# A change to a kernel

A Trainium2 kernel in raw Bass. Each change is traced through the code before it is run; then its result is given, and at the end why.

## The inputs

The reference program's inputs, by name, type and shape:

~~~text
L0_attn_x: float32 [2, 512, 256]
L0_attn_qkv_w: float32 [3072, 256]
L0_attn_qkv_b: float32 [3072]
L0_attn_out_w: float32 [256, 2048]
L0_attn_out_b: float32 [256]
L0_attn_sinks: float32 [32]
L0_ffn_ln1_w: float32 [256]
L0_ffn_wq: float32 [256, 2048]
L0_ffn_wk: float32 [256, 512]
L0_ffn_wv: float32 [256, 512]
L0_ffn_wo: float32 [2048, 256]
L0_ffn_ln2_w: float32 [256]
L0_ffn_gate_w: float32 [256, 8]
L0_ffn_w1: float32 [8, 256, 1024]
L0_ffn_w2: float32 [8, 1024, 256]
L0_ffn_w3: float32 [8, 256, 1024]
L0_c: float32 [2, 256]
L0_wmod: float32 [256, 1536]
~~~

## The kernel

This version passes the check below. Parts that the changes do not touch are left out, as marked.

~~~python
from contextlib import ExitStack
import concourse.bass as bass
from concourse import mybir
F32 = mybir.dt.float32
F32R = mybir.dt.float32r
U32 = mybir.dt.uint32
I32 = mybir.dt.int32
ALU = mybir.AluOpType
ACT = mybir.ActivationFunctionType
P = 128
BATCH, SEQ, D = 2, 512, 256
NT = BATCH * SEQ // P
TB = SEQ // P
KC = D // P
HD = 64
HALF = HD // 2
NKV, QM = 8, 4
HQ = QM * HD
# ... lines 19 to 26 left out
MAXT = ((MAXP + 1) * TP + XT * P + P - 1) // P - 2
# ... lines 28 to 33 left out
SEGU = NKV * TB
NU = 4 * SEGU
QUAD = 4 * TB
NQUAD = NU // QUAD
NG = NU // TB
def windowed(u):
    return u < 2 * SEGU
def keys(u):
    return min(u % TB + 1, 2) if windowed(u) else u % TB + 1
def first_key(u):
    return u % TB - keys(u) + 1
KT = [0]
for _u in range(NU):
# ... lines 47 to 52 stand in the diff
        return ("k", quad + 1, m - 6) if quad + 1 < NQUAD else None
    for first, part in ((0, 2), (3, 3), (9, 4), (12, 5)):
        if m in (first, first + 1):
# ... lines 56 to 68 stand in the diff
    yield from (("q", 1, i) for i in range(2))
def by_scalar(item):
    kind, index, _ = item
# ... lines 72 to 76 left out
ITEM, HIGH, PAIR, OUT = {}, {}, {}, []
def count_items():
    every = list(prologue_items())
# ... lines 80 to 86 stand in the diff
        high += by_scalar(item)
        HIGH[item] = high
        if item[0] in "qk" and item[2] == 1:
# ... lines 90 to 101 stand in the diff
    kd = nc.dram_tensor("kd", (2, P, 4, SEQ), F32, kind="Internal").ap()
    ctx = ExitStack()
    with ctx:
# ... lines 105 to 109 left out
        def sem(name):
            return ctx.enter_context(nc.semaphore(name))
        N_CONST = 12
        idn = sb("idn", [P, P])
        sink_b = sb("sink_b", [P, NKV * QM])
# ... lines 115 to 121 left out
        hb = sb("hb", [P, TB, D])
        hTh = sb("hTh", [P, KC, NT * P], F32R)
        hTl = sb("hTl", [P, KC, NT * P], F32R)
# ... lines 125 to 146 left out
        nmax = sb_att("nmax", [P, 4, QM])
        sums = sb_att("sums", [P, 4, QM])
        esin = sb_att("esin", [P, 4, QM])
# ... lines 150 to 152 left out
        wqraw = sb_att("wqraw", [P, KC, HQ])
        wkvraw = sb_att("wkvraw", [P, KC, 4 * HD])
        woraw = sb_att("woraw", [P, 2 * D])
        wqh = sb_att("wqh", [P, 2, KC, HQ], F32R)
        wql = sb_att("wql", [P, 2, KC, HQ], F32R)
        wkvh = sb_att("wkvh", [P, 2, KC, 4 * HD], F32R)
        wkvl = sb_att("wkvl", [P, 2, KC, 4 * HD], F32R)
        woh = sb_att("woh", [P, 2, 2 * D], F32R)
# ... lines 161 to 163 left out
        st = sb_att("st", [P, 2, 2, SEQ], F32R)
        tmp = sb_att("tmp", [P, 4, SEQ])
# ... lines 166 to 169 left out
        rdenx = sb_att("rdenx", [P, QM * HD])
        rS = sb_att("rS", [P, 2, 2 * P])
# ... lines 172 to 240 left out
        psO = bank("psO")
        psP = bank("psP")
# ... lines 243 to 248 left out
        ld_wq = sem("ld_wq")
        ld_wkv = sem("ld_wkv")
        ld_wo = sem("ld_wo")
        ld_q = sem("ld_q")
        ld_kt = sem("ld_kt")
        st_out = sem("st_out_of_stage")
# ... lines 255 to 270 left out
        v_h = sem("v_h")
        v_htl = sem("v_htl")
        v_pj = sem("v_pj")
        v_k0 = sem("v_k0")
        v_max = sem("v_max")
# ... lines 276 to 292 left out
        a_pj = sem("a_pj")
        a_exp = sem("a_exp")
        a_es = sem("a_es")
# ... lines 296 to 298 left out
        g_seq = sem("g_seq")
# ... lines 300 to 314 stand in the diff
        s_mod = sem("s_mod")
        s_trig = sem("s_trig")
        s_pj = sem("s_pj")
# ... lines 318 to 320 left out
        s_Y = sem("s_Y")
        s_rx = sem("s_rx")
        a_rx = sem("a_rx")
# ... lines 324 to 344 left out
        def wait(eng, signal, value):
            if value > 0:
                eng.wait_ge(signal, value)
        def apart(eng):
            eng.nop(nofuse=True)
# ... lines 350 to 358 left out
        def _(sp):
            def load_wq(g):
                wait(sp, g_wq, g)
                w = (w_attn if g < NG // 2 else w_ffn)[g % NKV].rearrange("p (k c) -> p k c", k=KC)
                for k in range(KC):
                    for r in range(2):
                        dst = wqraw[:, k, r * P:(r + 1) * P]
                        if g < NG // 2:
                            src = w[:, k, 0:HQ].rearrange("p (h r d) -> p h r d", h=QM, r=2)[:, :, r, :]
                            dst = dst.rearrange("p (h d) -> p h d", h=QM)
                        else:
                            src = w[:, k, r * P:(r + 1) * P]
                        sp.dma_start(dst, src).then_inc(ld_wq, 16)
# ... lines 372 to 383 left out
            def load_wo(g):
                wait(sp, g_wo, g)
                sp.dma_start(woraw[:, :], (wo_attn if g < NG // 2 else wo_ffn)[g % NKV]).then_inc(ld_wo, 16)
            def store_q(g):
                if g < NG // 2:
                    sp.wait_ge(g_pl, 2 * TURN["q", g])
                else:
                    sp.wait_ge(v_pj, ITEM["q", g, 1])
                wait(sp, ld_q, 64 * (g - 1))
                sp.dma_start(qd[g % 2], st[:, :, :, :].bitcast(F32).rearrange("p c r n -> p (c r) n")).then_inc(st_out, 16)
# ... lines 394 to 465 left out
            load_wq(1)
            store_q(0)
# ... lines 468 to 503 stand in the diff
            sp.wait_ge(v_slot, 1)
# ... lines 505 to 511 left out
        def _(pool):
            G = nc.gpsimd
            GA, GB = modb[:, :, 2 * D:3 * D], modb[:, :, 5 * D:6 * D]
# ... lines 515 to 520 left out
            def gate_rows(m, piece):
                if piece == 0:
                    link(G.tensor_scalar(gsign, m, 0.0, 2.0, ALU.is_ge, ALU.mult))
                elif piece == 1:
                    link(G.tensor_scalar(gsign, gsign, 1.0, None, ALU.subtract))
                elif piece == 2:
                    link(G.tensor_tensor(m, m, gsign, ALU.mult))
                elif piece == 3:
# ... lines 529 to 585 stand in the diff
                G.tensor_tensor(ol[:, u % 2, :], oS[:, u % 2, :], oh[:, u % 2, :], ALU.subtract).then_inc(g_ol, 1)
            def spread(u):
                pool.wait_ge(v_rden, u + 1)
                wait(pool, s_rx, u)
                apart(pool)
                G.tensor_copy(rdenx[:, :].rearrange("p (h d) -> p h d", h=QM),
                              rden[:, u % 4, :].unsqueeze(2).broadcast_to([P, QM, HD])).then_inc(g_rx, 1)
            def residual(t):
                pool.wait_ge(v_ye, t + 1)
                apart(pool)
# ... lines 596 to 655 stand in the diff
            for t in range(NT):
# ... lines 657 to 670 left out
        def _(pe):
            mm = nc.tensor.matmul
            turn = nc.tensor.transpose
# ... lines 674 to 682 left out
            def turn_trig():
                pe.wait_ge(ld_k, 16 * (N_CONST + 16))
                for i in range(2):
                    pe.wait_ge(a_trig, i + 1)
# ... lines 687 to 701 stand in the diff
                    for w, a in ((wqh, hTh), (wqh, hTl), (wql, hTh)):
# ... lines 703 to 713 stand in the diff
                    for w, a in ((wkvh, hTh), (wkvh, hTl), (wkvl, hTh)):
# ... lines 715 to 725 stand in the diff
                if bias and quad == 0 and t == 0:
# ... lines 727 to 733 left out
                if bias:
# ... lines 735 to 755 stand in the diff
                g = u // TB
                if j == 0 and u % TB == 0:
                    pe.wait_ge(ld_q, 64 * (g + 1))
                    pe.wait_ge(ld_kt, 64 * min(g + 1, NG // 2) + 32 * max(g + 1 - NG // 2, 0))
# ... lines 760 to 766 left out
            def turn_probs(u, k):
                kt = KT[u] + k + 1
                if k == 0:
                    pe.wait_ge(a_exp, QM * (u + 1))
                wait(pe, v_pl, kt - 2)
                for j in range(QM):
                    last = turn(psX[kt % 2][:, j * P:(j + 1) * P], probs(u, j)[:, k * P:(k + 1) * P], idn[:, :])
# ... lines 774 to 783 stand in the diff
                if k == 0:
                    wait(pe, v_os, u)
                    if u % QUAD < TB:
                        pe.wait_ge(v_pj, ITEM["v", u // QUAD, u % TB])
# ... lines 788 to 799 left out
            def out_project(u):
# ... lines 801 to 808 left out
                for i in range(2):
                    for a, w in ((oh, woh), (ol, woh), (oh, wol)):
                        last = mm(psY[t // 2][:, t % 2 * D:(t % 2 + 1) * D], a[:, u % 2, i * P:(i + 1) * P],
                                  w[:, g % 2, i * D:(i + 1) * D], start=(first and n == 0),
                                  stop=(g % NKV == NKV - 1 and n == 5), skip_group_check=True)
# ... lines 814 to 884 stand in the diff
                project_k(0, i)
            for t in range(TB):
                project_v(0, t)
            for n in range(2, 3 * BATCH):
# ... lines 889 to 895 stand in the diff
                    step_causal(u)
            def logits(t):
                n = 0
                for k in range(KC):
                    for a in (hTh, hTl):
                        n += 1
                        last = mm(psS[0][:, t * 2 * NE:(t + 1) * 2 * NE], a[:, k, t * P:(t + 1) * P], gw[:, k, :],
# ... lines 903 to 909 stand in the diff
            for t in range(TB, NT):
                pe.wait_ge(v_h, 4 * TB + t + 1)
                wait(pe, v_pl, KT[NU])
# ... lines 913 to 991 left out
        def _(act):
            copy = lambda o, i: nc.scalar.activation(o, i, ACT.Copy)
# ... lines 994 to 997 left out
            def high(item):
# ... lines 999 to 1006 stand in the diff
                    if index == 0 and part == 0:
# ... lines 1008 to 1014 left out
            def exp_head(u, j):
                act.wait_ge(v_max, QM * u + j + 1)
                if j == 0:
                    wait(act, v_rden, u - 3)
                pj = probs(u, j)
# ... lines 1020 to 1026 stand in the diff
                kt = KT[u] + k + 1
                act.wait_ge(s_X, kt)
                wait(act, s_PV, kt - 2)
                copy(pTh[:, kt % 2, :], psX[kt % 2][:, :]).then_inc(a_ph, 1)
# ... lines 1031 to 1037 stand in the diff
                copy(oh[:, u % 2, :], oS[:, u % 2, :]).then_inc(a_oh, 1)
            squared = [0]
# ... lines 1040 to 1053 left out
            def between(u):
# ... lines 1055 to 1072 left out
                    if r == 9:
                        root(5, b)
# ... lines 1075 to 1132 stand in the diff
            for j in range(4):
                for r in range(2):
# ... lines 1135 to 1138 left out
            act.wait_ge(ld_k, 16 * (N_CONST + 16))
            for i, src in ((0, costok), (1, sintok)):
# ... lines 1141 to 1148 stand in the diff
            act.wait_ge(v_seq, 1)
            copy(biasv[0:33, :], biasraw).then_inc(a_bias, 1)
            act.wait_ge(g_zero, 1)
            act.wait_ge(v_k0, 2)
# ... lines 1153 to 1160 stand in the diff
                else:
                    step_causal(u)
# ... lines 1163 to 1220 left out
        def _(dve):
# ... lines 1222 to 1231 left out
            SA, CA, GA, SB, CB, GB = (modb[:, :, i * D:(i + 1) * D] for i in range(6))
# ... lines 1233 to 1249 left out
            def rope(pair, part):
                kind, index = pair
# ... lines 1252 to 1264 left out
                ins.then_inc(v_pj, 1)
            def low(item):
# ... lines 1267 to 1275 stand in the diff
                    V.tensor_tensor(lo, psP[:, 0:4 * HD].rearrange("p (g d) -> p g d", g=4), hi, ALU.subtract).then_inc(v_pj, 1)
                else:
                    V.tensor_tensor(st[:, 1, part, :], psP[:, :], st[:, 0, part, :], ALU.subtract).then_inc(v_pj, 1)
            def take(item):
                if by_scalar(item):
                    low(item)
                else:
                    rope(item[:2], item[2])
            def mask_max(u, j):
                h = QM * u + j
                n = keys(u) * P
                dve.wait_ge(s_S, h + 1)
                if j == 0 and u >= TB:
                    dve.wait_ge(s_X, KT[u - TB + 1])
# ... lines 1290 to 1295 stand in the diff
                if windowed(u):
                    dve.wait_ge(a_es, u + 1)
                    V.tensor_tensor(den[:, u % 4, :], sums[:, u % 4, :], esink[:, u % 4, :], ALU.add).then_inc(v_den, 1)
                    dve.wait_ge(v_den, u + 1)
                    d = den
                V.reciprocal(rden[:, u % 4, :], d[:, u % 4, :]).then_inc(v_rden, 1)
            def probs_lo(u, k):
                kt = KT[u] + k + 1
                dve.wait_ge(a_ph, kt)
                V.tensor_tensor(pTl[:, kt % 2, :], psX[kt % 2][:, :], pTh[:, kt % 2, :], ALU.subtract).then_inc(v_pl, 1)
            def scale_out(u):
                dve.wait_ge(s_PV, KT[u + 1])
                wait(dve, g_ol, u - 1)
                dve.wait_ge(a_rx, u + 1)
                V.tensor_tensor(oS[:, u % 2, :], psO[:, 0:2 * P], rS[:, u % 2, :], ALU.mult).then_inc(v_os, 1)
            def take_y(n):
# ... lines 1312 to 1314 left out
                src = psY[t // 2][:, t % 2 * D:(t % 2 + 1) * D]
# ... lines 1316 to 1358 left out
            def expert_features(t):
# ... lines 1360 to 1414 stand in the diff
            for row in (0, 32):
# ... lines 1416 to 1430 left out
            link(V.tensor_scalar(CA, CA, 1.0, None, ALU.add))
# ... lines 1432 to 1440 stand in the diff
            rope(("q", 0), 1)
# ... lines 1442 to 1593 left out
    low = half * math.log(icl / (beta * 2 * math.pi)) / math.log(theta)
    high = half * math.log(icl / (alpha * 2 * math.pi)) / math.log(theta)
# ... lines 1596 to 1606 left out
    before = np.where(j <= i, NEG, 0.0)
# ... lines 1608 to 1612 left out
def kernel(L0_attn_x, L0_attn_qkv_w, L0_attn_qkv_b, L0_attn_out_w, L0_attn_out_b, L0_attn_sinks,
# ... lines 1614 to 1625 left out
    nq, nk = NKV * HQ, NKV * HD
# ... lines 1627 to 1652 left out
    for name, a in ins.items():
        arrays[f"in_{name}"] = np.ascontiguousarray(a)
        args.append(nc.dram_tensor(f"in_{name}", a.shape, mybir.dt.from_np(a.dtype), kind="ExternalInput").ap())
    for name in ("xg", "yg"):
        args.append(nc.dram_tensor(name, ((MAXT + 2) * P, D), F32, kind="Internal").ap())
# ... lines 1658 to 1661 left out
~~~

## The check

Each version is built for the chip and then run in the instruction-level simulator with its race detector on. The run must end, and the outputs must be finite and agree with the reference within bounds. A version can fail by a data race, a semaphore race, a deadlock, NaN or inf, wrong values, a read of memory that it has not written, or a refusal by the build. The simulator fills memory that was never written with NaN and refuses most reads of bytes that still belong to an earlier tile. The race detector takes semaphore waits and drains, with what follows from them, as order. Queue order serves between TensorE's matmuls and transposes, except in the row-tile case below; on another engine it does not order a compute instruction's write after an earlier compute instruction's read, whatever the distance. It also counts as data races, when nothing orders them, two engines on one PSUM bank and 32-partition quadrant, reads included; two matmuls from different row tiles of one tiling mode into one bank and quadrant; and two Pool instructions in which different Q7 cores both read or both write the same 16 partitions, the cores being counted from each operand's start partition. A wait on an engine's compute instruction covers its earlier compute instructions. Most reads of SBUF or PSUM bytes last written under another tensor's name are refused, padding included.

## Change 1, to the kernel above

~~~diff
--- before.py
+++ after.py
@@ -47,6 +47,8 @@
     KT.append(KT[-1] + keys(_u))
 def ahead(u):
     quad, m = divmod(u, QUAD)
+    if u % SEGU in (15, 18):
+        return ("f", 2 * (u // SEGU + 1) + (u % SEGU == 18), 0)
     if m in (5, 8, 11, 14):
         return ("v", quad + 1, m // 3 - 1) if quad + 1 < NQUAD else None
     if m in (6, 7):
@@ -56,13 +58,8 @@
             g = 4 * quad + part
             return ("q", g, m - first) if g < NG else None
     return None
-def turned(u):
-    seg, r = divmod(u, SEGU)
-    if r not in (14, 15):
-        return ()
-    return tuple(TB * (seg + 1) + 2 * (r - 14) + i for i in range(2))
 def prologue_items():
-    yield from (("f", t, 0) for t in range(TB))
+    yield from (("f", n, 0) for n in range(2))
     yield from (("q", 0, i) for i in range(2))
     yield from (("k", 0, i) for i in range(2))
     yield from (("v", 0, t) for t in range(TB))
@@ -80,7 +77,6 @@
     for u in range(NU):
         if ahead(u):
             every.append(ahead(u))
-        every += [("f", n, 0) for n in turned(u)]
     high = 0
     for p, item in enumerate(every):
         ITEM[item] = p + 1
@@ -90,12 +86,10 @@
             PAIR[item[:2]] = len(PAIR)
             OUT.append((OUT[-1] if OUT else 0) + (0 if item[:2] == ("k", 0) else 16))
 count_items()
-BANKED = []
-for _u in range(NU):
-    _n = BANKED[-1] if BANKED else sum(1 for _ in prologue_items())
-    BANKED.append(_n + (1 if ahead(_u) else 0) + len(turned(_u)))
 WPAIRS = [k for k in PAIR if not by_scalar((k[0], k[1], 0)) and k != ("k", 0)]
 TURN = {k: n + 1 for n, k in enumerate(WPAIRS)}
+def turns(u):
+    return 0 <= u < NU and ahead(u) is not None and ahead(u)[2] == 1 and ahead(u)[:2] in TURN
 def build(nc, x, w_attn, wo_attn, b_attn, outb, sinks, w_ffn, wo_ffn, ln1, ln2, gate, w_moe,
           cT, wmod, rope_cos, rope_sin, mask_win, mask_causal, ident, expert_ids, before, xg, yg, out):
     qd = nc.dram_tensor("qd", (2, P, 4, SEQ), F32, kind="Internal").ap()
@@ -300,15 +294,15 @@
         g_zero = sem("g_zero")
         g_pad = sem("g_pad")
         g_x = sem("g_x")
-        g_wqh = sem("g_wqh")
+        a_wqh = sem("a_wqh")
         g_wq = sem("g_wq")
-        g_wkvh = sem("g_wkvh")
+        a_wkvh = sem("a_wkvh")
         g_wkv = sem("g_wkv")
-        g_woh = sem("g_woh")
+        a_woh = sem("a_woh")
         g_wo = sem("g_wo")
-        g_es = sem("g_es")
+        v_es = sem("v_es")
         g_pa = sem("g_pa")
-        g_ph = sem("g_ph")
+        a_rh = sem("a_rh")
         g_pl = sem("g_pl")
         g_ol = sem("g_ol")
         g_rx = sem("g_rx")
@@ -468,36 +462,100 @@
             place_q(0)
             store_k(0)
             place_k(0)
-            load_wo(1)
             load_wq(2)
             load_wkv(1, 0)
             store_q(1)
             place_q(1)
             load_wq(3)
-            def step(u):
+            load_wkv(1, 1)
+            def place(g):
+                place_k(g)
+                place_q(g)
+            def step_window(u):
                 quad, m = divmod(u, QUAD)
-                g = u // TB
-                for at, part in ((3, 2), (5, 3), (12, 4), (15, 5)):
-                    if m == at and 4 * quad + part < NG:
-                        store_q(4 * quad + part)
-                if m % TB == 0 and g + 1 < NG:
-                    place_k(g + 1)
-                    if g >= 1:
+                g = 4 * quad
+                if m == 0:
+                    if quad:
+                        store_q(g + 1)
+                        place_k(g + 1)
                         place_q(g + 1)
-                if m == 1 and quad + 1 < NQUAD:
-                    load_wkv(quad + 1, 1)
-                for at, part in ((2, 4), (5, 5), (11, 6), (14, 7)):
-                    if m == at and 4 * quad + part < NG:
-                        load_wq(4 * quad + part)
-                if m == 3 and quad + 2 < NQUAD:
+                    else:
+                        place_k(1)
+                if m == 2:
+                    load_wq(g + 4)
+                if m == 3:
+                    load_wo(g + 1)
+                if m == 4:
                     load_wkv(quad + 2, 0)
-                if m == 9 and quad + 1 < NQUAD:
+                    store_q(g + 2)
+                    place(g + 2)
+                if m == 6:
+                    load_wq(g + 5)
+                if m == 7:
+                    load_wo(g + 2)
+                    store_q(g + 3)
+                if m == 8:
+                    place(g + 3)
+                if m == 10:
                     store_k(quad + 1)
-                for at, part in ((1, 1), (5, 2), (11, 3), (14, 4)):
-                    if m == at and 1 < 4 * quad + part < NG:
-                        load_wo(4 * quad + part)
+                    load_wq(g + 6)
+                if m == 11:
+                    load_wo(g + 3)
+                if m == 12:
+                    place_k(g + 4)
+                    load_wkv(quad + 2, 1)
+                if m == 13:
+                    store_q(g + 4)
+                    place_q(g + 4)
+                if m == 14:
+                    load_wq(g + 7)
+                if m == 15:
+                    load_wo(g + 4)
+            def step_causal(u):
+                quad, m = divmod(u, QUAD)
+                g = 4 * quad
+                more = quad + 1 < NQUAD
+                if m == 0:
+                    place(g + 1)
+                if m == 2:
+                    store_q(g + 2)
+                    if more:
+                        load_wq(g + 4)
+                    load_wo(g + 1)
+                if m == 4:
+                    place(g + 2)
+                    if quad + 2 < NQUAD:
+                        load_wkv(quad + 2, 0)
+                if m == 5:
+                    store_q(g + 3)
+                    if more:
+                        load_wq(g + 5)
+                if m == 7:
+                    load_wo(g + 2)
+                if m == 8:
+                    if more:
+                        store_k(quad + 1)
+                    place(g + 3)
+                if m == 10 and more:
+                    load_wq(g + 6)
+                if m == 11:
+                    if more:
+                        store_q(g + 4)
+                    load_wo(g + 3)
+                if m == 12:
+                    if more:
+                        place(g + 4)
+                    if quad + 2 < NQUAD:
+                        load_wkv(quad + 2, 1)
+                if m == 14 and more:
+                    store_q(g + 5)
+                    load_wq(g + 7)
+                    load_wo(g + 4)
             for u in range(NU):
-                step(u)
+                if u < 2 * SEGU - QUAD // 2:
+                    step_window(u)
+                else:
+                    step_causal(u)
             sp.wait_ge(s_ht, TB)
             sp.dma_start(before_s[:, :], before).then_inc(ld_before, 16)
             load_expert(0, range(NPC))
@@ -529,57 +587,41 @@
                     link(G.tensor_scalar(m, m, 0.25, None, ALU.max))
                 else:
                     link(G.tensor_tensor(m, m, gsign, ALU.mult))
-            def split_wq(g):
-                pool.wait_ge(ld_wq, 64 * (g + 1))
-                if g >= 2:
-                    pool.wait_ge(s_pj, ITEM["q", g - 2, 1])
-                apart(pool)
-                G.tensor_copy(wqh[:, g % 2, :, :], wqraw[:, :, :]).then_inc(g_wqh, 1)
-                pool.wait_ge(g_wqh, g + 1)
+            def low_wq(g):
+                pool.wait_ge(a_wqh, g + 1)
                 apart(pool)
                 G.tensor_tensor(wql[:, g % 2, :, :], wqraw[:, :, :], wqh[:, g % 2, :, :], ALU.subtract).then_inc(g_wq, 1)
-            def split_wkv(quad, which):
-                pool.wait_ge(ld_wkv, 64 * (2 * quad + which + 1))
-                if quad:
-                    pool.wait_ge(s_pj, ITEM["v", quad - 1, TB - 1] if which else ITEM["k", quad - 1, 1])
-                apart(pool)
-                G.tensor_copy(wkvh[:, which, :, :], wkvraw[:, :, :]).then_inc(g_wkvh, 1)
-                pool.wait_ge(g_wkvh, 2 * quad + which + 1)
+            def low_wkv(quad, which):
+                pool.wait_ge(a_wkvh, 2 * quad + which + 1)
                 apart(pool)
                 G.tensor_tensor(wkvl[:, which, :, :], wkvraw[:, :, :], wkvh[:, which, :, :], ALU.subtract).then_inc(g_wkv, 1)
-            def split_wo(g):
-                pool.wait_ge(ld_wo, 16 * (g + 1))
-                if g >= 2:
-                    pool.wait_ge(s_Y, TB * (g - 1))
-                apart(pool)
-                G.tensor_copy(woh[:, g % 2, :], woraw[:, :]).then_inc(g_woh, 1)
-                pool.wait_ge(g_woh, g + 1)
+            def low_wo(g):
+                pool.wait_ge(a_woh, g + 1)
                 apart(pool)
                 G.tensor_tensor(wol[:, g % 2, :], woraw[:, :], woh[:, g % 2, :], ALU.subtract).then_inc(g_wo, 1)
-            def rope_high(pair):
-                n = TURN[pair]
+            def low_weights(u):
+                quad, m = divmod(u, QUAD)
+                for at, part in ((0, 3), (4, 4), (8, 5), (12, 6)):
+                    if m == at and 4 * quad + part < NG:
+                        low_wq(4 * quad + part)
+                for at, part in ((1, 0), (5, 1), (9, 2), (13, 3)):
+                    if m == at and 4 * quad + part > 0:
+                        low_wo(4 * quad + part)
+                if m == 2 and quad + 1 < NQUAD:
+                    low_wkv(quad + 1, 1)
+                if m == 10 and quad + 2 < NQUAD:
+                    low_wkv(quad + 2, 0)
+            def rope_sum(pair):
                 pool.wait_ge(v_pj, ITEM[pair + (1,)])
                 apart(pool)
                 G.tensor_tensor(tmp[:, 0, :], tmp[:, 0, :], tmp[:, 1, :], ALU.subtract).then_inc(g_pa, 1)
                 G.tensor_tensor(tmp[:, 2, :], tmp[:, 2, :], tmp[:, 3, :], ALU.add).then_inc(g_pa, 1)
-                if PAIR[pair] > 0:
-                    pool.wait_ge(st_out, OUT[PAIR[pair] - 1])
-                pool.wait_ge(g_pa, 2 * n)
-                apart(pool)
-                G.tensor_copy(st[:, 0, 0, :], tmp[:, 0, :]).then_inc(g_ph, 1)
-                G.tensor_copy(st[:, 0, 1, :], tmp[:, 2, :]).then_inc(g_ph, 1)
             def rope_low(pair):
                 n = TURN[pair]
-                pool.wait_ge(g_ph, 2 * n)
-                apart(pool)
-                G.tensor_tensor(st[:, 1, 0, :], tmp[:, 0, :], st[:, 0, 0, :], ALU.subtract).then_inc(g_pl, 1)
-                G.tensor_tensor(st[:, 1, 1, :], tmp[:, 2, :], st[:, 0, 1, :], ALU.subtract).then_inc(g_pl, 1)
-            def sink_in(u):
-                pool.wait_ge(v_max, QM * (u + 1))
-                wait(pool, a_es, u - 3)
-                apart(pool)
-                g = u // TB % NKV
-                G.tensor_tensor(esin[:, u % 4, :], sink_b[:, g * QM:(g + 1) * QM], nmax[:, u % 4, :], ALU.add).then_inc(g_es, 1)
+                for r in range(2):
+                    pool.wait_ge(a_rh, 2 * n - 1 + r)
+                    apart(pool)
+                    G.tensor_tensor(st[:, 1, r, :], tmp[:, 2 * r, :], st[:, 0, r, :], ALU.subtract).then_inc(g_pl, 1)
             def out_low(u):
                 pool.wait_ge(a_oh, u + 1)
                 apart(pool)
@@ -596,60 +638,37 @@
                 link(G.tensor_tensor(yN[:, t, :], yN[:, t, :], GA[:, t // TB, :], ALU.mult))
                 G.tensor_tensor(xN[:, t, :], xN[:, t, :], yN[:, t, :], ALU.add).then_inc(g_x, 1)
             def step(u):
-                quad, m = divmod(u, QUAD)
                 seg, r = divmod(u, SEGU)
-                if 0 <= u - 1 < 2 * SEGU:
-                    sink_in(u - 1)
                 if 0 <= u - 4 < NU:
                     out_low(u - 4)
-                if 0 <= u - 2 < NU:
-                    spread(u - 2)
+                if seg in (1, 2) and 3 <= r < 3 + TB:
+                    residual(TB * (seg - 1) + r - 3)
+                if turns(u - 1):
+                    rope_low(ahead(u - 1)[:2])
                 if u < NU:
-                    for at, pair in ((2, ("q", 4 * quad + 2)), (5, ("q", 4 * quad + 3)), (8, ("k", quad + 1)),
-                                     (11, ("q", 4 * quad + 4)), (14, ("q", 4 * quad + 5))):
-                        if pair in TURN and m == at:
-                            rope_high(pair)
-                        if pair in TURN and m == at + 1:
-                            rope_low(pair)
-                    if m == 0:
-                        split_wo(4 * quad) if quad else None
-                        if quad + 1 < NQUAD:
-                            split_wkv(quad + 1, 0)
-                    if m == 1:
-                        split_wq(4 * quad + 3)
-                    if m == 3 and quad + 1 < NQUAD:
-                        split_wkv(quad + 1, 1)
-                    if m == 4:
-                        split_wo(4 * quad + 1)
-                        if quad + 1 < NQUAD:
-                            split_wq(4 * quad + 4)
-                    if m == 10:
-                        split_wo(4 * quad + 2)
-                        if quad + 1 < NQUAD:
-                            split_wq(4 * quad + 5)
-                    if m == 13:
-                        split_wo(4 * quad + 3)
-                        if quad + 1 < NQUAD:
-                            split_wq(4 * quad + 6)
-                    if seg in (1, 2) and 3 <= r < 3 + TB:
-                        residual(TB * (seg - 1) + r - 3)
-                    if seg in (0, 2) and 20 <= r < 25:
-                        gate_rows(GA if seg == 0 else GB, r - 20)
+                    low_weights(u)
+                if turns(u):
+                    rope_sum(ahead(u)[:2])
+                if 0 <= u - 1 < NU:
+                    spread(u - 1)
+                if seg in (0, 2) and 20 <= r < 25:
+                    gate_rows(GA if seg == 0 else GB, r - 20)
             G.memset(sq[:, :], 0.0).then_inc(g_zero, 1)
-            split_wq(0)
-            split_wkv(0, 0)
-            split_wkv(0, 1)
+            low_wq(0)
+            low_wkv(0, 0)
+            low_wkv(0, 1)
             pads = vpad[:, :, :, :, 0:8 * HD].rearrange("p a c t (g x) -> p (a c t) g x", x=2 * HD)[:, :, :, 0:HD]
             G.memset(pads.bitcast(F32), 0.0)
             G.memset(vpad[:, :, :, :, 8 * HD:9 * HD].rearrange("p a c t x -> p (a c t) x").bitcast(F32), 0.0).then_inc(g_pad, 1)
-            rope_high(("q", 0))
+            rope_sum(("q", 0))
             rope_low(("q", 0))
-            split_wq(1)
-            split_wo(0)
-            rope_high(("q", 1))
+            low_wq(1)
+            low_wo(0)
+            rope_sum(("q", 1))
             rope_low(("q", 1))
-            split_wq(2)
-            for u in range(NU + 4):
+            low_wkv(1, 0)
+            low_wq(2)
+            for u in range(NU + 5):
                 step(u)
             pool.wait_ge(v_slot, 1)
             pool.wait_ge(st_zero, 16 * 15)
@@ -687,15 +706,13 @@
                     for t in range(TB):
                         last = turn(psX[i][:, t * P:(t + 1) * P], tmp[:, 2 + i, t * P:(t + 1) * P], idn[:, :])
                     last.then_inc(s_trig, 1)
-            def begin_item(item, u=None):
+            def begin_item(item):
                 wait(pe, v_pj, ITEM[item] - 1)
-                if u is not None and u >= 2:
-                    pe.wait_ge(a_rx, min(u - 1, NU))
-            def project_q(g, i, u=None):
-                begin_item(("q", g, i), u)
+            def project_q(g, i):
+                begin_item(("q", g, i))
                 seg = g // NKV
                 pe.wait_ge(g_wq, g + 1)
-                pe.wait_ge(v_pj, ITEM["f", TB * (seg + 1) - 1, 0])
+                pe.wait_ge(v_pj, ITEM["f", 2 * seg + 1, 0])
                 b = seg % BATCH
                 n = 0
                 for k in range(KC):
@@ -703,11 +720,11 @@
                         n += 1
                         last = mm(psP[:, :], w[:, g % 2, k, i * P:(i + 1) * P], a[:, k, b * SEQ:(b + 1) * SEQ], start=(n == 1), stop=(n == 3 * KC))
                 last.then_inc(s_pj, 1)
-            def project_k(quad, i, u=None):
-                begin_item(("k", quad, i), u)
+            def project_k(quad, i):
+                begin_item(("k", quad, i))
                 seg = quad // 2
                 pe.wait_ge(g_wkv, 2 * quad + 1)
-                pe.wait_ge(v_pj, ITEM["f", TB * (seg + 1) - 1, 0])
+                pe.wait_ge(v_pj, ITEM["f", 2 * seg + 1, 0])
                 b = seg % BATCH
                 n = 0
                 for k in range(KC):
@@ -715,11 +732,11 @@
                         n += 1
                         last = mm(psP[:, :], w[:, 0, k, i * P:(i + 1) * P], a[:, k, b * SEQ:(b + 1) * SEQ], start=(n == 1), stop=(n == 3 * KC))
                 last.then_inc(s_pj, 1)
-            def project_v(quad, t, u=None):
-                begin_item(("v", quad, t), u)
+            def project_v(quad, t):
+                begin_item(("v", quad, t))
                 seg = quad // 2
                 pe.wait_ge(g_wkv, 2 * quad + 2)
-                pe.wait_ge(v_pj, ITEM["f", TB * (seg + 1) - 1, 0])
+                pe.wait_ge(v_pj, ITEM["f", 2 * seg + 1, 0])
                 at = (seg % BATCH * TB + t) * P
                 n = 0
                 bias = seg < 2
@@ -735,21 +752,24 @@
                     c = quad % 2 * 4 * HD
                     last = mm(psP[:, 0:4 * HD], pick[:, :], biasv[:, c:c + 4 * HD], start=False, stop=True)
                 last.then_inc(s_pj, 1)
-            def turn_features(n, u=None):
-                begin_item(("f", n, 0), u)
-                pe.wait_ge(v_h, n + 1)
-                src = hb[:, n % TB, :]
+            def turn_features(n):
+                begin_item(("f", n, 0))
+                pe.wait_ge(v_h, 2 * n + 2)
                 for k in range(KC):
-                    last = turn(psP[:, k * P:(k + 1) * P], src[:, k * P:(k + 1) * P], idn[:, :])
+                    for i in range(2):
+                        last = turn(psP[:, (2 * k + i) * P:(2 * k + i + 1) * P],
+                                    hb[:, (2 * n + i) % TB, k * P:(k + 1) * P], idn[:, :])
                 last.then_inc(s_pj, 1)
-            def project(item, u):
+            def project(item):
                 kind, index, part = item
                 if kind == "q":
-                    project_q(index, part, u)
+                    project_q(index, part)
                 elif kind == "k":
-                    project_k(index, part, u)
+                    project_k(index, part)
+                elif kind == "v":
+                    project_v(index, part)
                 else:
-                    project_v(index, part, u)
+                    turn_features(index)
             def scores(u, j):
                 h = QM * u + j
                 wait(pe, v_max, h - 1)
@@ -774,10 +794,8 @@
                 last.then_inc(s_X, 1)
             def turn_scale(u):
                 pe.wait_ge(g_rx, u + 1)
-                pe.wait_ge(v_pj, BANKED[min(u + 1, NU - 1)])
-                wait(pe, a_rx, u)
                 for i in range(2):
-                    last = turn(psP[:, i * P:(i + 1) * P], rdenx[:, i * P:(i + 1) * P], idn[:, :])
+                    last = turn(psO[:, (2 + i) * P:(3 + i) * P], rdenx[:, i * P:(i + 1) * P], idn[:, :])
                 last.then_inc(s_rx, 1)
             def values(u, k):
                 kt = KT[u] + k + 1
@@ -814,71 +832,65 @@
                         n += 1
                 last.then_inc(s_Y, 1)
             def step_window(u):
-                item = ahead(u) if u < NU else None
-                old = 0 <= u - 2 < NU
-                nk = keys(u - 2) if old else 0
+                nk = keys(u - 2) if u >= 2 else 0
+                scores(u, 0)
                 if nk > 0:
                     turn_probs(u - 2, 0)
-                if 0 <= u - 3 < NU:
-                    values(u - 3, keys(u - 3) - 1)
-                scores(u, 0)
-                scores(u, 1)
-                if old:
-                    turn_scale(u - 2)
+                if u >= 3 and keys(u - 3) > 1:
+                    values(u - 3, 0)
                 if nk > 1:
                     turn_probs(u - 2, 1)
-                if item:
-                    project(item, u)
-                if 0 <= u - 4 < NU:
-                    out_project(u - 4)
+                if u >= 3:
+                    values(u - 3, keys(u - 3) - 1)
+                scores(u, 1)
+                if u >= 3:
+                    turn_scale(u - 3)
                 scores(u, 2)
+                if u >= 5:
+                    out_project(u - 5)
                 scores(u, 3)
-                if nk > 1:
-                    values(u - 2, 0)
-                for n in turned(u):
-                    turn_features(n, u)
+                if ahead(u):
+                    project(ahead(u))
             def step_causal(u):
                 now = u < NU
-                item = ahead(u) if now else None
                 nk = keys(u - 2) if u - 2 < NU else 0
                 if now:
                     scores(u, 0)
                 if nk > 0:
                     turn_probs(u - 2, 0)
-                    turn_scale(u - 2)
                 if now:
                     scores(u, 1)
+                if u == 2 * SEGU:
+                    values(u - 3, 0)
+                if u - 3 < NU:
+                    values(u - 3, keys(u - 3) - 1)
+                if now:
+                    scores(u, 2)
+                if u - 3 < NU:
+                    turn_scale(u - 3)
                 if nk > 1:
                     turn_probs(u - 2, 1)
-                if u - 3 < NU:
-                    values(u - 3, keys(u - 3) - 1)
-                if item:
-                    project(item, u)
-                if u - 4 < NU:
-                    out_project(u - 4)
+                if now:
+                    scores(u, 3)
+                if now and ahead(u):
+                    project(ahead(u))
                 if nk > 2:
                     turn_probs(u - 2, 2)
-                if now:
-                    scores(u, 2)
                 if nk > 1:
                     values(u - 2, 0)
+                if nk > 2:
+                    values(u - 2, 1)
                 if nk > 3:
                     turn_probs(u - 2, 3)
-                if nk > 2:
-                    values(u - 2, 1)
-                if now:
-                    scores(u, 3)
+                out_project(u - 5)
                 if nk > 3:
                     values(u - 2, 2)
-                if now:
-                    for n in turned(u):
-                        turn_features(n, u)
             pe.wait_ge(v_cb, KC * BATCH)
             modulation(0)
             modulation(1)
             turn_trig()
-            for t in range(TB):
-                turn_features(t)
+            for n in range(2):
+                turn_features(n)
             for i in range(2):
                 project_q(0, i)
             for i in range(2):
@@ -889,7 +901,7 @@
                 modulation(n)
             for i in range(2):
                 project_q(1, i)
-            for u in range(NU + 4):
+            for u in range(NU + 5):
                 if u < 2 * SEGU:
                     step_window(u)
                 else:
@@ -903,7 +915,7 @@
                                   start=(t == 0 and n == 1), stop=(n == 2 * KC), skip_group_check=True)
                 last.then_inc(s_rt, 1)
             pe.wait_ge(v_gate, 1)
-            pe.wait_ge(v_pj, ITEM["f", 5 * TB - 1, 0])
+            pe.wait_ge(v_pj, ITEM["f", 9, 0])
             pe.wait_ge(v_max, QM * NU)
             for t in range(TB):
                 logits(t)
@@ -999,8 +1011,8 @@
                 kind, index, part = item
                 act.wait_ge(s_pj, ITEM[item])
                 if kind == "f":
-                    t = index % NT
-                    copy(hTh[:, :, t * P:(t + 1) * P], psP[:, 0:D].rearrange("p (k n) -> p k n", k=KC)).then_inc(a_pj, 1)
+                    at = index % TB * 2 * P
+                    copy(hTh[:, :, at:at + 2 * P], psP[:, :].rearrange("p (k n) -> p k n", k=KC)).then_inc(a_pj, 1)
                 elif kind == "v":
                     if index >= 2:
                         act.wait_ge(s_PV, KT[QUAD * (index - 1)])
@@ -1020,7 +1032,7 @@
                 nc.scalar.activation(pj, pj, ACT.Exp, bias=nmax[:, u % 4, j:j + 1], scale=-1.0,
                                      accum_out=sums[:, u % 4, j:j + 1]).then_inc(a_exp, 1)
             def sink_exp(u):
-                act.wait_ge(g_es, u + 1)
+                act.wait_ge(v_es, u + 1)
                 wait(act, v_den, u - 3)
                 nc.scalar.activation(esink[:, u % 4, :], esin[:, u % 4, :], ACT.Exp).then_inc(a_es, 1)
             def probs_hi(u, k):
@@ -1031,7 +1043,7 @@
             def scale_of(u):
                 act.wait_ge(s_rx, u + 1)
                 wait(act, v_os, u - 1)
-                copy(rS[:, u % 2, :], psP[:, 0:2 * P]).then_inc(a_rx, 1)
+                copy(rS[:, u % 2, :], psO[:, 2 * P:4 * P]).then_inc(a_rx, 1)
             def out_hi(u):
                 act.wait_ge(v_os, u + 1)
                 wait(act, s_Y, u - 1)
@@ -1075,58 +1087,93 @@
                 if seg == 4 and r in (2, 4):
                     for i in range(2):
                         square(TB + r - 2 + i, (v_ye, 3 * TB + r - 1 + i))
+            def high_wq(g):
+                act.wait_ge(ld_wq, 64 * (g + 1))
+                if g >= 2:
+                    act.wait_ge(s_pj, ITEM["q", g - 2, 1])
+                copy(wqh[:, g % 2, :, :], wqraw[:, :, :]).then_inc(a_wqh, 1)
+            def high_wkv(quad, which):
+                act.wait_ge(ld_wkv, 64 * (2 * quad + which + 1))
+                if quad:
+                    act.wait_ge(s_pj, ITEM["v", quad - 1, TB - 1] if which else ITEM["k", quad - 1, 1])
+                copy(wkvh[:, which, :, :], wkvraw[:, :, :]).then_inc(a_wkvh, 1)
+            def high_wo(g):
+                act.wait_ge(ld_wo, 16 * (g + 1))
+                if g >= 2:
+                    act.wait_ge(s_Y, TB * (g - 1))
+                copy(woh[:, g % 2, :], woraw[:, :]).then_inc(a_woh, 1)
+            def high_weights(u):
+                quad, m = divmod(u, QUAD)
+                for at, part in ((0, 3), (4, 4), (8, 5), (12, 6)):
+                    if m == at and 4 * quad + part < NG:
+                        high_wq(4 * quad + part)
+                for at, part in ((1, 0), (5, 1), (9, 2), (13, 3)):
+                    if m == at and 4 * quad + part > 0:
+                        high_wo(4 * quad + part)
+                if m == 2 and quad + 1 < NQUAD:
+                    high_wkv(quad + 1, 1)
+                if m == 10 and quad + 2 < NQUAD:
+                    high_wkv(quad + 2, 0)
+            def rope_high(pair):
+                n = TURN[pair]
+                if PAIR[pair] > 0:
+                    act.wait_ge(st_out, OUT[PAIR[pair] - 1])
+                for r in range(2):
+                    act.wait_ge(g_pa, 2 * n - 1 + r)
+                    copy(st[:, 0, r, :], tmp[:, 2 * r, :]).then_inc(a_rh, 1)
             def step_window(u):
                 item = ahead(u)
                 nk = keys(u - 2) if u >= 2 else 0
-                if u >= 1:
-                    sink_exp(u - 1)
+                high_weights(u)
                 if nk > 0:
                     probs_hi(u - 2, 0)
                 exp_head(u, 0)
                 if u >= 3:
-                    out_hi(u - 3)
-                if nk > 0:
-                    scale_of(u - 2)
+                    scale_of(u - 3)
                 if nk > 1:
                     probs_hi(u - 2, 1)
+                if u >= 4:
+                    out_hi(u - 4)
                 exp_head(u, 1)
+                exp_head(u, 2)
                 if item and by_scalar(item):
                     high(item)
-                exp_head(u, 2)
+                if u >= 1:
+                    sink_exp(u - 1)
+                if turns(u - 1):
+                    rope_high(ahead(u - 1)[:2])
                 exp_head(u, 3)
                 between(u)
-                for n in turned(u):
-                    high(("f", n, 0))
             def step_causal(u):
                 now = u < NU
-                item = ahead(u) if now else None
                 nk = keys(u - 2) if u - 2 < NU else 0
+                if now:
+                    high_weights(u)
+                if nk > 0:
+                    probs_hi(u - 2, 0)
+                if now:
+                    exp_head(u, 0)
+                if u - 3 < NU:
+                    scale_of(u - 3)
+                if now:
+                    exp_head(u, 1)
                 if u == 2 * SEGU:
                     sink_exp(u - 1)
-                if now:
-                    exp_head(u, 0)
-                if nk > 0:
-                    probs_hi(u - 2, 0)
-                    scale_of(u - 2)
                 if nk > 1:
                     probs_hi(u - 2, 1)
                 if now:
-                    exp_head(u, 1)
-                if u - 3 < NU:
-                    out_hi(u - 3)
-                if item:
-                    high(item)
+                    exp_head(u, 2)
                 if nk > 2:
                     probs_hi(u - 2, 2)
+                if now and ahead(u):
+                    high(ahead(u))
                 if nk > 3:
                     probs_hi(u - 2, 3)
                 if now:
-                    exp_head(u, 2)
                     exp_head(u, 3)
+                if u - 4 < NU:
+                    out_hi(u - 4)
                 between(u)
-                if now:
-                    for n in turned(u):
-                        high(("f", n, 0))
             act.wait_ge(ld_c, 32)
             nc.scalar.activation(cE[:, :], cS[:, :], ACT.Exp, scale=-1.0).then_inc(a_ec, 1)
             b_q = b_attn.rearrange("(g c) -> c g", c=QKV)
@@ -1141,8 +1188,11 @@
                 copy(tmp[:, 2 + i, :].rearrange("p (t j d) -> p t j d", t=TB, j=4),
                      src[:, :, HALF:HD].unsqueeze(2).broadcast_to([P, TB, 4, HALF])).then_inc(a_trig, 1)
             root(0, None)
-            for t in range(TB):
-                high(("f", t, 0))
+            high_wq(0)
+            high_wkv(0, 0)
+            for n in range(2):
+                high(("f", n, 0))
+            high_wkv(0, 1)
             for i, dst in ((0, cosT), (1, sinT)):
                 act.wait_ge(s_trig, i + 1)
                 copy(dst[:, :], psX[i][:, :]).then_inc(a_trig, 1)
@@ -1153,8 +1203,14 @@
             for r in range(2):
                 act.wait_ge(v_k0, 2 + r)
                 copy(st0[:, 0, r, :], tmp0[:, 2 * r, :]).then_inc(a_k0, 1)
+            rope_high(("q", 0))
             for t in range(TB):
                 high(("v", 0, t))
+            high_wq(1)
+            high_wo(0)
+            rope_high(("q", 1))
+            high_wkv(1, 0)
+            high_wq(2)
             for u in range(NU + 5):
                 if u < 2 * SEGU:
                     step_window(u)
@@ -1267,9 +1323,9 @@
                 kind, index, part = item
                 dve.wait_ge(a_pj, HIGH[item])
                 if kind == "f":
-                    t = index % NT
-                    V.tensor_tensor(hTl[:, :, t * P:(t + 1) * P], psP[:, 0:D].rearrange("p (k n) -> p k n", k=KC),
-                                    hTh[:, :, t * P:(t + 1) * P], ALU.subtract).then_inc(v_pj, 1)
+                    at = index % TB * 2 * P
+                    V.tensor_tensor(hTl[:, :, at:at + 2 * P], psP[:, :].rearrange("p (k n) -> p k n", k=KC),
+                                    hTh[:, :, at:at + 2 * P], ALU.subtract).then_inc(v_pj, 1)
                 elif kind == "v":
                     lo, hi = (vpad[:, index % 2, c, part, HD:9 * HD].rearrange("p (g x) -> p g x", x=2 * HD)[:, :, 0:HD]
                               for c in (1, 0))
@@ -1290,6 +1346,11 @@
                 apart(dve)
                 V.tensor_tensor_reduce(probs(u, j), psS[j % 2][:, 0:n], mcau[:, SEQ - n:], -SCALE, 3e38,
                                        ALU.add, ALU.min, nmax[:, u % 4, j:j + 1]).then_inc(v_max, 1)
+            def sink_in(u):
+                dve.wait_ge(v_max, QM * (u + 1))
+                wait(dve, a_es, u - 3)
+                g = u // TB % NKV
+                V.tensor_tensor(esin[:, u % 4, :], sink_b[:, g * QM:(g + 1) * QM], nmax[:, u % 4, :], ALU.add).then_inc(v_es, 1)
             def denominator(u):
                 dve.wait_ge(a_exp, QM * (u + 1))
                 d = sums
@@ -1360,55 +1421,51 @@
                 V.scalar_tensor_tensor(rows_of(t), yN[:, t, :], rs[:, t:t + 1], ln2_b[:, :],
                                        ALU.mult, ALU.mult).then_inc(v_h, 1)
             def step_window(u):
-                item = ahead(u)
                 nk = keys(u - 2) if u >= 2 else 0
-                if u >= 1:
-                    denominator(u - 1)
+                if u >= 1 and ahead(u - 1):
+                    take(ahead(u - 1))
                 mask_max(u, 0)
+                if u >= 2:
+                    denominator(u - 2)
                 mask_max(u, 1)
+                mask_max(u, 2)
                 if nk > 0:
                     probs_lo(u - 2, 0)
+                if u >= 1:
+                    sink_in(u - 1)
                 if u >= 3:
                     scale_out(u - 3)
-                if item:
-                    take(item)
-                mask_max(u, 2)
                 if nk > 1:
                     probs_lo(u - 2, 1)
                 mask_max(u, 3)
                 between(u)
-                for n in turned(u):
-                    low(("f", n, 0))
             def step_causal(u):
                 now = u < NU
-                item = ahead(u) if now else None
                 nk = keys(u - 2) if u - 2 < NU else 0
+                if now and ahead(u - 1):
+                    take(ahead(u - 1))
+                if u - 3 < NU and keys(u - 3) > 3:
+                    probs_lo(u - 3, 3)
                 if now:
                     mask_max(u, 0)
-                if u - 1 < NU:
-                    denominator(u - 1)
-                if now:
                     mask_max(u, 1)
                 if nk > 0:
                     probs_lo(u - 2, 0)
+                if u == 2 * SEGU:
+                    sink_in(u - 1)
+                if now:
+                    mask_max(u, 2)
+                if u - 3 < NU:
+                    scale_out(u - 3)
+                if u - 2 < NU:
+                    denominator(u - 2)
                 if nk > 1:
                     probs_lo(u - 2, 1)
-                if u - 3 < NU:
-                    scale_out(u - 3)
-                if item:
-                    take(item)
                 if now:
-                    mask_max(u, 2)
+                    mask_max(u, 3)
                 if nk > 2:
                     probs_lo(u - 2, 2)
-                if now:
-                    mask_max(u, 3)
-                if nk > 3:
-                    probs_lo(u - 2, 3)
                 between(u)
-                if now:
-                    for n in turned(u):
-                        low(("f", n, 0))
             link(V.memset(biasv[:, :].bitcast(F32), 0.0))
             link(V.memset(pick[:, :].bitcast(F32), 0.0))
             link(V.memset(ones[:, :], 1.0))
@@ -1432,9 +1489,8 @@
             finish_root(0, slice(0, NT))
             for t in range(TB):
                 modulate(hb[:, t, :], xN, t, CA, SA).then_inc(v_h, 1)
-                if t:
-                    low(("f", t - 1, 0))
-            low(("f", TB - 1, 0))
+            for n in range(2):
+                low(("f", n, 0))
             dve.wait_ge(ld_k, 16 * (N_CONST + 16))
             dve.wait_ge(a_trig, 4)
             rope(("q", 0), 0)
~~~

### Trace

1. Diff in order.
- `ahead`/`turned`: "f" items become 256-token pairs at u%32 = 15 and 18. The prologue has two.
- `BANKED` goes and `turns(u)` comes.
- Semaphores: `g_wqh`, `g_wkvh`, `g_woh`, `g_ph` and `g_es` become `a_wqh`, `a_wkvh`, `a_woh`, `a_rh` and `v_es`.
- SP: new load/store/place schedule.
- Pool: keeps the low halves, `rope_sum`, `rope_low` and `spread(u-1)`.
- PE: `turn_scale` moves from psP to psO columns 256:512. Step order changes and `out_project` runs at u-5.
- ACT: takes the high copies, `rope_high`, `scale_of` from psO and `out_hi(u-4)`.
- DVE: takes `sink_in`, `take(ahead(u-1))` and `denominator(u-2)`.

2. Item indices. SEGU = 32, QUAD = 16. u%32 = 15 is m = 15 and 18 is m = 2, both otherwise free in `ahead`. Segment 0 gives f 2,3; segment 3 gives f 8,9. `ITEM["f", 9, 0]` and `ITEM["f", 2*seg+1, 0]` therefore exist. f 8 lands at `index % TB * 2 * P` = 0, batch 0. The first reader of a new segment is the k item at u%32 = 22, after 18. The PSUM layout `(2*k+i)*P` matches `(k n)` with n = 256, and four 128-column transposes fill one bank of 512. Does overwriting hTh race with PE reads? Segment s reads batch s%2 while f fills the other batch; ACT waits `s_pj` ITEM, covering all earlier projections. Closed.

3. psP without `a_rx`. `turn_scale` no longer writes psP, so during attention its users are the items alone, chained by `v_pj, ITEM[item] - 1`. The removed wait protected only the departed user.

4. psO shared by values, scale transposes, ACT and DVE. For unit 10: `values(10, 0)` waits `v_os` 10, so `scale_out(9)` is complete, and that waited `a_rx` 10. In window step 13 PE issues values(10,0), values(10,1), then `turn_scale(10)`; TensorE issue order serves here. ACT waits `s_rx` 11, which covers those matmuls. DVE waits `a_rx` 11 before reading the bank, so the ACT and DVE reads are also ordered. The next PE write, values(11,0), waits `v_os` 11. Could the transpose clear an open accumulation? By the Trainium skill's PSUM page a start clears bits over the whole bank, even for disjoint columns. In step_causal, values(u-3, last) precedes `turn_scale(u-3)`, and values(u-2, 0) comes after it. No group is open.

5. The window/causal boundary. Step 63 handles values of 60. Step 64 issues values(61,0) specially, values(61,1), then values(62,0) through nk = 2. Step 65 issues values(62,1). None is missing or repeated. At the end, step NU+2 = 130 issues values(127,3) and turn_scale(127); step 132 issues out_project(127), inside `range(NU + 5)`. DVE delays only `probs_lo(u-3, 3)`; turn_probs(u-1, 0) needs only `v_pl` KT[u-1]-1, met by k = 2.

6. Does an engine cycle arise in a step? Window step 20: ACT `scale_of(17)` needs turn_scale(17), after scores(20,1), needing mask_max(19,3). DVE mask_max(20,2) needs scores(20,2), whose `v_max` need is mask_max(20,0). `scale_out(17)` then has ACT's result. turn_scale(17) needs spread(17), Pool step 18, fed by denominator(17) at DVE step 19. Pool can lag harmlessly: spread(17) needs `s_rx` 17 from PE step 19. In window step 21, whose item is a v item, `high(item)` waits for the project at the end of PE step 21, which needs take(20), first in DVE step 21. In causal order `probs_hi(u-2,2)` follows that project too and has no circular need.

7. Sink and denominator slots. `sink_in` now reads nmax on DVE, and queue order does not protect a later same-engine write. Slot u%4 is rewritten by mask_max(u,0), after `s_S`. scores(u,0) waits `v_max` 4u-1, a DVE instruction in step u-1, later than sink_in(u-4) in step u-3. This covers the read. esin is protected by `a_es` u-3. Is rden overwritten before spread(u-4) reads it? denominator(u) waits exp_head(u,3), which follows scale_of(u-3), hence turn_scale(u-3) and spread(u-3). It closes too.

8. Weights. For quad 1, high_wq(8) at m = 4 waits q6 part 1, projected at m = 1. Part 5 at m = 8 waits m = 4, part 6 at 12 waits m = 10, part 3 at 0 waits m = 13 of the previous quad. Loads at m = 2, 6, 10, 14 precede them. high_wo(g) at step 4g+1 needs `s_Y` 4(g-1), reached by out_project(4g-5) in PE step 4g. It is used at 4g+5. For wkv, loads at m = 4 and 12 precede copies at m = 10 and next m = 2. The raw buffer is free only after `g_wq`, `g_wkv` or `g_wo`, each behind the ACT copy.

9. Rope staging. rope_high waits `st_out` of the previous pair, then `g_pa` 2n-1+r. rope_low waits `a_rh`, so st[:,1] also follows the store, and its tmp read follows the sum. For the pair ending at m = 4, ACT step 5 needs store_q(g+2) at SP m = 4; SP's earlier waits there are Pool steps 0 to 2 and finished scores. For m = 7 the store at SP m = 7 needs low_wo from Pool m = 5. For m = 10 and 13 the stores are at 10 and 13. In quad 3 the k item is scalar: ACT step 6 needs store_q(15), which uses Pool step 5. SP switches at u = 56, so store_k is at m = 8, before the scalar q item at m = 9. Both forms agree on earlier work.

10. Prologue. ACT high_wq(0), high_wkv(0,0), high_wkv(0,1) match Pool's low order; then q0, wq1, wo0, q1, wkv(1,0), wq2 on both. SP's load_wkv(1,1) waits for low_wkv(1,0), reachable without step 0.

11. out_project one step later. DVE's `take_y` placement in `between` is left out. The printed ACT line at r = 2 wants `v_ye` 3TB+2, that is unit 29 of the segment, now issued in PE step r = 2; at r = 4 unit 31, issued at r = 4. Both are reachable. residual at r = 3..6 is later still. oh slot reuse: out_hi(u-4) needs out_project(u-6), PE step u-1.

12. Forecast: no fault follows from printed lines. The riskiest new access is the scale transpose inside psO, closed by `wait(pe, v_os, u)` and `a_rx`. The remaining risk is a deadlock through the unseen `between` placements.

Verdict before the run: it passes the check (chance of passing: 80 in 100).

### Result

The version passed the check. It also gave the right result on a Trainium2 chip.

## Why change 1 passed

A near version failed with a data race:

~~~text
PsumBankConflict: PSUM bank conflict (core 0): PE WRITE(psP) and the earlier Activation READ(psP) both use PSUM bank 5, partitions 0-31, and nothing orders them: the earlier instruction is Activation instruction #65 and engine PE is only synchronized with Activation instructions through #59.
Prior Instruction I-12412 : ACT Activation wait:S[s_rx]>=1 out=[dt.float32@rS_set:[[512, 128], [1, 256]]] in=[dt.float32@psP_set:[[512, 128], [1, 256]], 0, 1, 0] func=ActivationFunctionType.Copy  update:S[a_rx]++1
[cut]
~~~

From that version to this one:

~~~diff
--- before.py
+++ after.py
@@ -1044,5 +1044,5 @@
                 act.wait_ge(s_rx, u + 1)
                 wait(act, v_os, u - 1)
-                copy(rS[:, u % 2, :], psP[:, 0:2 * P]).then_inc(a_rx, 1)
+                copy(rS[:, u % 2, :], psO[:, 2 * P:4 * P]).then_inc(a_rx, 1)
             def out_hi(u):
                 act.wait_ge(v_os, u + 1)
~~~

The riskiest change moves the scale transpose and its copy from psP to psO, while `begin_item` loses `pe.wait_ge(a_rx, min(u - 1, NU))`. This holds because writer and reader move together. `turn_scale` writes `psO[:, (2 + i) * P:(3 + i) * P]` and `scale_of` copies `psO[:, 2 * P:4 * P]` after `s_rx`.

Before the next unit's values write psO, PE waits `wait(pe, v_os, u)`. `scale_out` had waited `a_rx`, so that one wait covers the ACT and DVE reads. The values of a unit are all issued before its `turn_scale`, so no accumulation group is open in the bank.

In the near version `scale_of` still read psP. psP items wait only `v_pj, ITEM[item] - 1`, which covers item copies and not this read. The message says exactly this: `Activation READ(psP)`, instruction #65, bank 5, with PE synchronized only through #59. The conflicting PE write is not identified; likely it is the next item. In the kernel before the change, the removed `a_rx` wait and the one in `turn_scale` protected the psP read.

The rule that two engines may not touch one bank and quadrant unordered, reads included, is in the check and in the Trainium skill's PSUM page. This version passed on the chip; the near version's chip run is not shown.

The trace in hindsight. The forecast was right. Step 4 decides it, with step 3 on why psP could lose `a_rx`.

Step 2 is false in "the first reader of a new segment is the k item at u%32 = 22": `m == 5` returns a v item, so the first is at 21, still after 18. Step 8's "loads at m = 2, 6, 10, 14" holds for the window form; `step_causal` loads at 2, 5, 10, 14, also before the copies.

Step 8's raw wkv wait, step 9's scalar k item in quad 3 and step 11's `between` rest on left-out lines. The pass settles the deadlock doubt of step 12.

To carry over. When a PSUM intermediate moves to another bank and the old bank's wait is dropped, check that every writer and reader moved too, and that the new bank's next write waits, directly or through a chain, for each reader.
